# A change to a kernel

A Trainium2 kernel in raw Bass. Each change is traced through the code before it is run; then its result is given, and at the end why.

## The inputs

From the reference program:

~~~python
kernel_name = 'mk_macaron_d1_jaxref_r8_032874'
_drawn_inputs = setup_inputs
def setup_inputs(seed: int=0):
    np.random.seed(seed)
    _w = jnp.asarray
    def _L0_attn_setup():
        import jax, jax.numpy as jnp
        import numpy as np
        BATCH, SEQ, D_MODEL, N_HEADS, D_HEAD = (2, 256, 256, 16, 128)
        ATTN_SCALE = np.sqrt(D_HEAD).astype(np.float32)
        IGNORE = jnp.float32(-100000.0)
        key = jax.random.key(seed)
        ks = jax.random.split(key, 5)
        init = 1.0 / np.sqrt(D_MODEL)
        return {'x': jax.random.normal(ks[0], (BATCH, SEQ, D_MODEL), jnp.float32), 'W_Q': jax.random.normal(ks[1], (N_HEADS, D_MODEL, D_HEAD), jnp.float32) * init, 'W_K': jax.random.normal(ks[2], (N_HEADS, D_MODEL, D_HEAD), jnp.float32) * init, 'W_V': jax.random.normal(ks[3], (N_HEADS, D_MODEL, D_HEAD), jnp.float32) * init, 'W_O': jax.random.normal(ks[4], (N_HEADS, D_HEAD, D_MODEL), jnp.float32) * init, 'b_Q': jnp.zeros((N_HEADS, D_HEAD), jnp.float32), 'b_K': jnp.zeros((N_HEADS, D_HEAD), jnp.float32), 'b_V': jnp.zeros((N_HEADS, D_HEAD), jnp.float32), 'b_O': jnp.zeros((D_MODEL,), jnp.float32)}
    _L0_attn_in = _L0_attn_setup()
    def _L0_ffn_setup():
        import jax, jax.numpy as jnp
        import numpy as np
        H = 256
        E = 8
        TOP_K = 2
        I_MOE = 176
        I_SH = 704
        BS, NT = (2, 64)
        key = jax.random.key(seed)
        ks = jax.random.split(key, 7)
        s = lambda d: (1.0 / np.sqrt(d)).astype(np.float32)
        return {'hidden_states': jax.random.normal(ks[0], (BS, NT, H), jnp.float32), 'gate_w': jax.random.normal(ks[1], (E, H), jnp.float32) * s(H), 'w1': jax.random.normal(ks[2], (E, 2 * I_MOE, H), jnp.float32) * s(H), 'w2': jax.random.normal(ks[3], (E, H, I_MOE), jnp.float32) * s(I_MOE), 'shared_gate_up_w': jax.random.normal(ks[4], (2 * I_SH, H), jnp.float32) * s(H), 'shared_down_w': jax.random.normal(ks[5], (H, I_SH), jnp.float32) * s(I_SH), 'shared_gate_w': jax.random.normal(ks[6], (1, H), jnp.float32) * s(H)}
    _L0_ffn_in = _L0_ffn_setup()
    _d = {'L0_attn_x': _L0_attn_in['x'], 'L0_attn_W_Q': _L0_attn_in['W_Q'], 'L0_attn_W_K': _L0_attn_in['W_K'], 'L0_attn_W_V': _L0_attn_in['W_V'], 'L0_attn_W_O': _L0_attn_in['W_O'], 'L0_attn_b_Q': _L0_attn_in['b_Q'], 'L0_attn_b_K': _L0_attn_in['b_K'], 'L0_attn_b_V': _L0_attn_in['b_V'], 'L0_attn_b_O': _L0_attn_in['b_O'], 'L0_ffn_gate_w': _L0_ffn_in['gate_w'], 'L0_ffn_w1': _L0_ffn_in['w1'], 'L0_ffn_w2': _L0_ffn_in['w2'], 'L0_ffn_shared_gate_up_w': _L0_ffn_in['shared_gate_up_w'], 'L0_ffn_shared_down_w': _L0_ffn_in['shared_down_w'], 'L0_ffn_shared_gate_w': _L0_ffn_in['shared_gate_w']}
    _x0 = _d['L0_attn_x']
    _d['L0_attn_x'] = jax.random.normal(jax.random.fold_in(jax.random.key(seed), 1), (4, 256, 256), dtype=_x0.dtype)
    del _x0
    return _d
def setup_inputs(seed=0):
    import zlib
    import numpy as np
    out = dict(_drawn_inputs(seed))
    spreads = {'L0_attn_b_Q': (0.0, 0.1),
     'L0_attn_b_K': (0.0, 0.1),
     'L0_attn_b_V': (0.0, 0.1),
     'L0_attn_b_O': (0.0, 0.1)}
    factors = {}
    for name, (base, spread) in spreads.items():
        noise = np.random.default_rng([zlib.crc32(name.encode()), seed]).standard_normal(out[name].shape)
        drawn = base * np.exp(spread * noise) if base else spread * noise
        out[name] = jnp.asarray(drawn.astype(out[name].dtype))
    for name, factor in factors.items():
        out[name] = (out[name] * factor).astype(out[name].dtype)
    return out
~~~

## The kernel

This version passes the check below. Parts that the changes do not touch are left out, as marked.

~~~python
import numpy as np
import concourse.bass as bass
from concourse import mybir
from contextlib import ExitStack
FP32 = mybir.dt.float32
FP32R = mybir.dt.float32r
BF16 = mybir.dt.bfloat16
I32 = mybir.dt.int32
ALU = mybir.AluOpType
ACT = mybir.ActivationFunctionType
AX = mybir.AxisListType
P = 128
BATCH, SEQ, D = 4, 256, 256
TOK = BATCH * SEQ
NT = TOK // P
KD = D // P
HALF = 512
# ... lines 18 to 28 stand in the diff
NG = NE + 1
NH, DH = 16, 128
NP = NH // 2
NM = TOP_K * NT + NE - 1
# ... lines 33 to 38 stand in the diff
YR = 6
NST = 4
NIN = 8
EPS = 1e-5
IGNORE = -100000.0
BIG = 3.0e38
INV_SCALE = 1.0 / float(np.sqrt(np.float32(DH)))
# ... lines 46 to 56 left out
C_ID = 0
# ... lines 58 to 92 left out
def macaron(nc, x_in, consts, wgate, wgu, wd, w1, w2, wqkv, wo, bqkv, bo, out):
    ctx = ExitStack()
    with ctx:
        def sbuf(name, shape, dt=FP32, stack=ctx):
            return stack.enter_context(nc.sbuf_tensor(name, shape, dt))
        def sem(name):
            return ctx.enter_context(nc.semaphore(name))
# ... lines 100 to 105 left out
        xT_h = sbuf("xT_h", [P, KD, TOK], FP32R)
        xT_l = sbuf("xT_l", [P, KD, TOK], FP32R)
        wg_h = sbuf("wg_h", [P, KD, P], FP32R)
        wg_l = sbuf("wg_l", [P, KD, P], FP32R)
# ... lines 110 to 112 left out
        wgu_h, wd_h, w1_h, area_h = weights("h", FP32R, ctx)
        with ExitStack() as raw_stack:
            wgu_r, wd_r, w1_r, area_r = weights("r", FP32, raw_stack)
        wgu_l, wd_l, w1_l, area_l = weights("l", FP32R, ctx)
        rank_w = sbuf("rank_w", [P, 2, P], BF16)
# ... lines 118 to 121 left out
        bank = [ctx.enter_context(nc.psum_tensor(f"bank{b}", [P, HALF], FP32)) for b in range(8)]
        ident = cst[:, C_ID:C_ID + P]
# ... lines 124 to 141 left out
        s_proj = sem("a_proj")
# ... lines 143 to 145 left out
        def attn_w(t, kind):
            if kind == "w":
                return t[:, 0:QKV].rearrange("p (t k e) -> p t k e", t=3, k=KD)
            if kind == "z":
                return t[:, QKV:QKV + 2 * TOK].rearrange("p (h n) -> p h n", h=2)
            return t[:, QKV + 2 * TOK:QKV + 2 * TOK + 2 * D].rearrange("p (h n) -> p h n", h=2)
        def split_matmuls(pe, psum, lhs, rhs, first, last):
# ... lines 153 to 158 stand in the diff
                          start=True, stop=True)
        def norm_sems(tag):
            return {n: sem(f"{n}_{tag}") for n in ("stats", "mv", "rstd", "xn", "xt", "xth", "xtl")}
        def norm_stat(dve, s, j):
            dve.bn_stats(stats[:, j, :], x_res[:, j, :]).then_inc(s["stats"], 1)
        def norm_aggr(dve, s, half):
# ... lines 165 to 171 left out
        def norm_rstd(pool, s, half):
            js = slice(half * HT, (half + 1) * HT)
            pool.wait_ge(s["mv"], (half + 1) * HT)
            pool.tensor_tensor(rstd[:, js], mv[:, js, 1], power[:, 0, :], ALU.add).then_inc(s["rstd"], 1)
            pool.wait_ge(s["rstd"], 2 * half + 1)
            pool.tensor_tensor(rstd[:, js], rstd[:, js], power[:, 1, :], ALU.pow).then_inc(s["rstd"], 1)
        def norm_apply(dve, s, half):
            dve.wait_ge(s["rstd"], 2 * half + 2)
            for j in range(half * HT, (half + 1) * HT):
                dve.tensor_scalar(xn[:, j, :], x_res[:, j, :], mv[:, j, 0:1], rstd[:, j:j + 1],
                                  ALU.subtract, ALU.mult).then_inc(s["xn"], 1)
# ... lines 183 to 190 left out
        def norm_high(act, s, half, banks):
            for k in range(KD):
                act.wait_ge(s["xt"], KD * half + k + 1)
                act.activation(xT_h[:, k, half * HALF:(half + 1) * HALF], bank[banks[k]][:, :],
                               ACT.Copy).then_inc(s["xth"], 1)
        def norm_low(dve, s, half, banks):
            cols = slice(half * HALF, (half + 1) * HALF)
            for k in range(KD):
                dve.wait_ge(s["xth"], KD * half + k + 1)
                dve.tensor_tensor(xT_l[:, k, cols], bank[banks[k]][:, :], xT_h[:, k, cols].bitcast(FP32),
                                  ALU.subtract).then_inc(s["xtl"], 1)
        def norm_wait(pe, s, half):
            pe.wait_ge(s["xth"], KD * (half + 1))
            pe.wait_ge(s["xtl"], KD * (half + 1))
        norm1, norm2, norm3 = norm_sems("norm1"), norm_sems("norm2"), norm_sems("norm3")
        def ffn(tag, first, n, after):
            y_in, in_uses = list(y_before), list(in_before)
            loc = ExitStack()
# ... lines 209 to 217 stand in the diff
                hs = [sb(f"hs{b}", [P, HALF]) for b in range(2)]
                hT_h = sb("hT_h", [P, SC, HALF], FP32R)
                hT_l = sb("hT_l", [P, SC, HALF], FP32R)
                rows = sb("rows", [P, 4, D])
# ... lines 222 to 224 left out
                assert len(ye) == YR
                xeT_h = [sb(f"xeT_h{b}", [P, KD * P], FP32R) for b in range(2)]
                xeT_l = [sb(f"xeT_l{b}", [P, KD * P], FP32R) for b in range(2)]
                row_hot = rows[:, :, :].rearrange("p a b -> p (a b)").bitcast(BF16).rearrange("p (a b) -> p a b", b=P)
                assert row_hot.shape[1] == TOK // P * TOP_K
                token_hot = sb("token_hot", [P, TOP_K * NT, 2, NM], BF16)
                slot_row = sb("slot_row", [P, TOP_K * NT], I32)
                slot_tile = sb("slot_tile", [P, TOP_K * NT], I32)
# ... lines 233 to 240 stand in the diff
                sel = sb("sel", [P, TOP_K, NT, NE])
                tok_f = sel[:, :, :, :].rearrange("p t a b -> p (t a b)")[:, 0:NM]
                assigned = sb("assigned", [P, NT + 1, NE], BF16)
# ... lines 244 to 247 left out
                assert NT == NE
# ... lines 249 to 252 left out
                slot_f = sb("slot_f", [P, TOP_K * NT])
                slot_i = sb("slot_i", [P, TOP_K * NT], I32)
# ... lines 255 to 294 left out
                s_th = sem(f"s_th_{tag}")
                s_thh = sem(f"s_thh_{tag}")
                s_thl = sem(f"s_thl_{tag}")
                s_ed = sem(f"s_ed_{tag}")
                s_ye = sem(f"s_ye_{tag}")
                s_add = s_adds[tag]
                s_out = None if first else sem("s_out")
# ... lines 302 to 331 left out
                def job_high(act, q):
                    _, raw, high, _ = jobs[q]
                    act.wait_ge(s_in[q % NIN], 16 * (in_uses[q % NIN] + q // NIN + 1))
                    act.activation(flat(high), flat(raw), ACT.Copy).then_inc(s_wh, 1)
                def job_low(eng, q, done):
                    _, raw, high, low = jobs[q]
                    eng.wait_ge(s_wh, q + 1)
                    eng.tensor_tensor(flat(low), flat(raw), flat(high).bitcast(FP32), ALU.subtract).then_inc(done, 1)
# ... lines 340 to 350 left out
                def attention_high(act, t):
# ... lines 352 to 354 left out
                    act.activation(area_h[:, cols], w_raw[:, cols], ACT.Copy).then_inc(s_qh, 2)
# ... lines 356 to 362 left out
                def run_sp(sp):
# ... lines 364 to 370 left out
                    for q, (src, raw, _, _) in enumerate(jobs):
                        if not first and q == 0:
                            sp.wait_ge(s_proj, PROJ * NP)
# ... lines 374 to 441 left out
                def run_act(act):
# ... lines 443 to 445 left out
                    if first:
                        act.wait_ge(s_gate_in, 16)
                        act.activation(flat(wg_h[:, :, :]), wg_raw, ACT.Copy).then_inc(s_gh, 1)
# ... lines 449 to 451 left out
                    def logits_out(half):
                        act.wait_ge(s_lgt, half + 1)
                        for a in range(2):
                            act.activation(lgT[2 * half + a][0:NG, :], bank[6][0:NG, a * D:(a + 1) * D],
                                           ACT.Copy).then_inc(s_lgt_sb, 1)
# ... lines 457 to 465 left out
                    def shared_high(c):
# ... lines 467 to 469 left out
                        product = shared_product(c)
                        act.activation(hT_h[0:product.shape[0], c % SC, :], product, ACT.Copy).then_inc(s_hh, 1)
                    def tile_high(m, b):
                        act.wait_ge(s_tx, m + 1)
                        act.activation(xeT_h[b][:, :], bank[b][:, 0:KD * P], ACT.Copy).then_inc(s_txh, 1)
# ... lines 475 to 509 left out
                    shared_high(8)
                    shared_silu(9)
                    tile_high(0, 0)
                    shared_high(9)
# ... lines 514 to 520 stand in the diff
                    def tile_out(m, b):
                        act.wait_ge(s_ed, m + 1)
                        if m >= YR:
                            act.wait_ge(s_yst[m % YR], 16 * ring_uses(m, YR))
                        act.activation(ye[m % YR][:, :], bank[6 + b][:, 0:D], ACT.Copy).then_inc(s_ye, 1)
# ... lines 526 to 542 left out
                def run_dve(dve):
# ... lines 544 to 551 left out
                    def route():
# ... lines 553 to 559 left out
                        link(dve.scalar_tensor_tensor(dl[:, :, :], sel[:, 0], -BIG, dl[:, :, :], ALU.mult, ALU.add))
                        link(dve.tensor_reduce(best2[:, :], dl[:, :, :], op=ALU.max, axis=AX.X))
                        assert steps[0] == R1
# ... lines 563 to 566 left out
                        dve.tensor_tensor(assigned[:, 0:NT, :], sel[:, 0], sel[:, 1], ALU.add).then_inc(s_assigned, 1)
                    def shared_mul(c):
                        dve.wait_ge(s_silu, c + 1)
                        product = shared_product(c)
                        dve.tensor_tensor(product, hs[c % 2][0:product.shape[0], :], product,
                                          ALU.mult).then_inc(s_hm, 1)
                    def shared_low(c):
# ... lines 574 to 580 stand in the diff
                        dve.scalar_tensor_tensor(x_res[:, j, :], bank[6 + j % 2][:, 0:D], gates_r[:, 1, j:j + 1],
                                                 x_res[:, j, :], ALU.mult, ALU.add).then_inc(s_dnv, 1)
                    def slots():
                        dve.wait_ge(s_rank, 1)
# ... lines 585 to 588 left out
                        link(dve.tensor_reduce(tiles_of[:, :], cmp[:, :, :], op=ALU.add, axis=AX.X))
# ... lines 590 to 592 left out
                        link(dve.tensor_reduce(base[:, :], cmp[:, :, :], op=ALU.add, axis=AX.X))
                        link(dve.scalar_tensor_tensor(slot[:, :, :],
                                                      base[:, :].unsqueeze(1).to_broadcast([P, NT, NE]), float(P),
                                                      rank[:, 0:NT, :], ALU.mult, ALU.add))
# ... lines 597 to 600 left out
                        dve.tensor_reduce(slot_f[:, :], sel[:, :, :, :].rearrange("p t a b -> p (t a) b"),
                                          op=ALU.add, axis=AX.X).then_inc(s_route, 1)
# ... lines 603 to 649 left out
                    def tile_low(m, b):
                        dve.wait_ge(s_txh, m + 1)
                        dve.tensor_tensor(xeT_l[b][:, :], bank[b][:, 0:KD * P], xeT_h[b][:, :].bitcast(FP32),
                                          ALU.subtract).then_inc(s_txl, 1)
# ... lines 654 to 656 left out
                    if first:
# ... lines 658 to 666 left out
                        dve.tensor_tensor(flat(wg_l[:, :, :]), wg_raw, flat(wg_h[:, :, :]).bitcast(FP32),
                                          ALU.subtract).then_inc(s_gl, 1)
# ... lines 669 to 717 left out
                    lows_of("out3")
                    shared_mul(9)
                    tile_low(0, 0)
# ... lines 721 to 727 stand in the diff
                        dve.tensor_tensor(he[b][:, :], he[b][:, :], bank[2 + b][:, IM:2 * IM],
                                          ALU.mult).then_inc(s_em, 1)
                    tile_low(1, 1)
# ... lines 731 to 744 left out
                    def add(h):
                        a, t = divmod(h, TOP_K)
                        for j in (2 * a, 2 * a + 1):
                            if t == 0:
                                dve.wait_ge(s_y[Y_BUF[j]], y_count(j))
                            else:
                                dve.wait_ge(s_add, pair_added(j) - 4 + j % 2 + 1)
                            w = gates_r[:, 0, j:j + 1] if t == 0 else cw2[:, j:j + 1]
                            dve.scalar_tensor_tensor(x_res[:, j, :], y_buf(j)[:, t, :], w, x_res[:, j, :],
                                                     ALU.mult, ALU.add).then_inc(s_add, 1)
                    dve.wait_ge(s_dnv, NT // 2)
                    for c in range(SC + AHEAD, 2 * SC):
                        shared_mul(c)
                        shared_low(c)
                    for a in range(2):
                        for h in range(TOP_K * a, TOP_K * (a + 1)):
                            add(h)
                        if after:
                            dve.wait_ge(s_add, 2 * TOP_K * (a + 1))
# ... lines 764 to 769 left out
                        norm_aggr(dve, after, 0)
                    dve.wait_ge(s_dnv, NT // 2 + 2)
                    for h in range(NT // 2, NT // 2 + TOP_K):
# ... lines 773 to 782 stand in the diff
                def run_pe(pe):
                    if first:
                        pe.wait_ge(s_zero, 1)
                        some = token_hot[:, :, :, :].rearrange("p a b c -> p (a b c)")
                        for _ in range(WARM[0]):
                            pe.matmul(bank[7][:, :], some[:, 0:P], some[:, 0:HALF], start=True, stop=True)
                        pe.wait_ge(s_cst, 16)
# ... lines 790 to 807 stand in the diff
                        if first and c < SC - 1:
                            pe.wait_ge(s_wh, c + 1)
                            wait_low(pe, c)
                        toks = slice(half * HALF, (half + 1) * HALF)
                        for g in range(2 if ch < SC - 1 else 1):
                            if g and between:
                                between()
                            if not first and c == 0 and g == 0:
                                pe.wait_ge(s_ov, BATCH * NP)
                            if c >= 2 and g == 0 and (c - 2) % SC < SC - 1:
# ... lines 818 to 820 left out
                            for k in range(KD):
                                at = ch * CH + (g * KD + k) * P
                                last = split_matmuls(pe, bank[2 * (c % 2) + g][:, :],
                                                     (wgu_h[:, at:at + P], wgu_l[:, at:at + P]),
                                                     (xT_h[:, k, toks], xT_l[:, k, toks]), k == 0, k == KD - 1)
                        last.then_inc(s_up, 1)
                    def shared_down(half, pair):
                        j0 = 4 * half + 2 * pair
                        for cs in (range(SC - 1), range(SC - 1, SC)):
                            for j in (j0, j0 + 1):
                                if pair and cs[0] == 0:
                                    pe.wait_ge(s_dnv, j - 1)
                                toks = slice((j % 4) * P, (j % 4 + 1) * P)
                                for c in cs:
# ... lines 835 to 845 stand in the diff
                        pe.wait_ge(s_lgt_sb, 4)
                        for j in range(NT):
                            last = pe.transpose(bank[4][:, j * NG:(j + 1) * NG],
                                                lgT[j // 2][0:NG, (j % 2) * P:(j % 2 + 1) * P],
                                                cst[0:NG, C_ID:C_ID + NG])
                        last.then_inc(s_logits, 1)
                    def ranks():
                        pe.wait_ge(s_rw, 2 if first else 1)
                        pe.wait_ge(s_assigned, 1)
                        pe.matmul(bank[5][:, 0:(NT + 1) * NE], rank_w[:, 0, :],
                                  assigned[:, :, :].rearrange("p a b -> p (a b)"), start=True, stop=False)
                        for j in range(NT):
                            last = pe.matmul(bank[5][:, (j + 1) * NE:(NT + 1) * NE], rank_w[:, 1, :],
                                             assigned[:, j, :].unsqueeze(1).to_broadcast([P, NT - j, NE]),
                                             start=False, stop=j == NT - 1)
                        last.then_inc(s_rank, 1)
                    def slot_tokens():
                        pe.wait_ge(s_hot, 3)
                        for q in range(TOP_K * NT):
                            last = pe.matmul(bank[5][:, 0:2 * NM], row_hot[:, q, :],
                                             token_hot[:, q, :, :].rearrange("p a b -> p (a b)"),
                                             start=q == 0, stop=q == TOP_K * NT - 1)
                        last.then_inc(s_inv, 1)
                    def tile_in(r, b, q=0):
                        pe.wait_ge(s_xe[r % XR], 16 * (ring_uses(r, XR) + q + 1))
                        for k in range(KD):
                            last = pe.transpose(bank[b][:, k * P:(k + 1) * P],
                                                xe[r % XR][:, k * P:(k + 1) * P], ident)
                        last.then_inc(s_tx, 1)
# ... lines 875 to 879 left out
                    norm_wait(pe, n, 1)
# ... lines 881 to 897 left out
                    def next_experts(m):
                        pe.reg_mov(e_down, e_turn)
                        pe.reg_mov(e_turn, e_up)
                        pe.reg_load(e_up, tile_e[0:1, bass.ds(m, 1)])
                    def up(m, b):
# ... lines 903 to 905 left out
                        for k in range(KD):
                            part = slice(k * P, (k + 1) * P)
                            last = split_matmuls(pe, bank[2 + b][:, 0:2 * IM],
                                                 (xeT_h[b][:, part], xeT_l[b][:, part]),
                                                 (w1_h[:, e, k, :], w1_l[:, e, k, :]), k == 0, k == KD - 1)
# ... lines 911 to 934 stand in the diff
                        inner_turn(m - 1, 1 - b)
                        down(m - 2, b, guard)
# ... lines 937 to 944 stand in the diff
                        wait_low(pe, early + NE - 1)
                    pe.wait_ge(s_expert, 1)
                    for reg in (e_up, e_turn):
                        pe.reg_load(reg, tile_e[0:1, 0:1])
                    up(0, 0)
                    next_experts(1)
                    tile_in(2, 0)
                    pe.wait_ge(s_hl, SC + AHEAD)
                    up(1, 1)
                    next_experts(2)
# ... lines 955 to 986 left out
        def attention():
            loc = ExitStack()
            with loc:
                def sb(name, shape, dt=FP32):
                    return sbuf(f"{name}_a", shape, dt, loc)
                w_h, zT_h, wo_h = [attn_w(area_h, kind) for kind in "wzo"]
                w_l, zT_l, wo_l = [attn_w(area_l, kind) for kind in "wzo"]
# ... lines 994 to 1021 left out
                U = 2 * BATCH
                ORDER = ("A0 A1 A3 A2 O3 V0 S0 S1 B0 S2 V1 T0 S3 V2 B3 T1 M0 B1 B2 T2 M1 S4 T3 M2 S5 S6 "
# ... lines 1024 to 1029 left out
                BANKED = [item for item in ORDER if item[0] in "ABVO"]
                BANK = {item: at % 2 for at, item in enumerate(BANKED)}
# ... lines 1032 to 1037 left out
                def run_sp(sp):
                    sp.wait_ge(n["xt"], KD)
# ... lines 1040 to 1048 left out
                def run_pool(pool):
# ... lines 1050 to 1053 left out
                    def split_qkv(i, c):
# ... lines 1055 to 1057 left out
                        pool.wait_ge(s_proj, PROJ * (i - 1) + last_use)
                        cols = slice(c * PIECE, (c + 1) * PIECE)
                        pool.tensor_tensor(w_flat(w_h)[:, cols], w_raw[:, cols], zero.to_broadcast([P, PIECE]),
                                           ALU.add).then_inc(s_qh, 1)
# ... lines 1062 to 1067 left out
                    def out_bias():
                        pool.wait_ge(s_bo, 16)
                        pool.wait_ge(n["xn"], NT)
                        for bt in range(BATCH):
                            r = x_res[:, 2 * bt:2 * bt + 2, :]
                            pool.tensor_tensor(r, r, bo_sb[:, :].unsqueeze(1).to_broadcast([P, 2, D]),
                                               ALU.add).then_inc(s_bo, 1)
                    def split_out(i, more):
# ... lines 1076 to 1078 left out
                        pool.tensor_tensor(o_flat(wo_h), wo_raw, zero.to_broadcast([P, 2 * D]),
                                           ALU.add).then_inc(s_woh, 1)
                        pool.wait_ge(s_woh, i + 1)
                        pool.tensor_tensor(o_flat(wo_l), wo_raw, o_flat(wo_h).bitcast(FP32),
                                           ALU.subtract).then_inc(s_wol, 1)
# ... lines 1084 to 1115 left out
                def run_act(act):
                    def proj(i, item):
                        act.wait_ge(s_proj, PROJ * i + PROJECTED.index(item) + 1)
                        src = bank[BANK[item]][:, :]
                        x = int(item[1])
                        if item[0] == "V":
                            act.activation(proj_out(item), src, ACT.Copy).then_inc(s_pa, 1)
# ... lines 1123 to 1131 left out
                    def turned(i, u):
                        act.wait_ge(s_pt, U * i + u + 1)
                        act.activation(pT[u % 2][:, :], bank[5 + u % 2][:, 0:3 * P], ACT.Copy).then_inc(s_ptv, 1)
# ... lines 1135 to 1153 left out
                def run_dve(dve):
                    dve.wait_ge(s_adds["f0"], TOP_K * NT)
# ... lines 1156 to 1159 left out
                    def proj(i, item):
                        dve.wait_ge(s_proj, PROJ * i + PROJECTED.index(item) + 1)
# ... lines 1162 to 1165 left out
                        else:
                            dve.tensor_scalar(proj_out(item), src, bias[:, x // 2, x % 2:x % 2 + 1], None,
                                              ALU.add).then_inc(s_pv, 1)
                    def masked(i, u):
                        b = u % NS
                        at = U * i + u
                        dve.wait_ge(s_sc, at + 1)
                        dve.scalar_tensor_tensor(s[b][:, :], bank[3 + u % 2][:, 0:3 * P], -INV_SCALE,
                                                 cst[:, C_MASK:C_MASK + 3 * P], ALU.mult, ALU.max).then_inc(s_sm, 1)
                        dve.wait_ge(s_sm, at + 1)
# ... lines 1176 to 1182 left out
                    def z_low(i, u):
# ... lines 1184 to 1186 left out
                        dve.scalar_tensor_tensor(zT_l[:, h, cols], bank[ZB[u % 2]][:, 0:SEQ],
                                                 bias[:, 2, h:h + 1], zT_h[:, h, cols].bitcast(FP32),
                                                 ALU.add, ALU.subtract).then_inc(s_zl, 1)
                    def added(i, bt):
                        dve.wait_ge(s_o, BATCH * i + bt + 1)
                        r = x_res[:, 2 * bt:2 * bt + 2, :].rearrange("p a b -> p (a b)")
                        dve.tensor_tensor(r, r, bank[BANK[f"O{bt}"]][:, :], ALU.add).then_inc(s_ov, 1)
# ... lines 1194 to 1226 left out
                def run_pe(pe):
                    def bank_free(i, item, fresh):
                        at = BANKED.index(item)
# ... lines 1230 to 1244 left out
                    def proj(i, item, fresh):
                        kind, x = item[0], int(item[1])
                        b = bank[BANK[item]]
                        bank_free(i, item, fresh)
                        if kind == "V":
                            for j in range(2):
                                toks = slice((2 * x + j) * P, (2 * x + j + 1) * P)
                                for k in range(KD):
                                    last = split_matmuls(pe, b[:, j * 2 * DH:(j + 1) * 2 * DH],
                                                         (xT_h[:, k, toks], xT_l[:, k, toks]),
                                                         (w_h[:, 2, k, :], w_l[:, 2, k, :]), k == 0, k == KD - 1)
                        else:
                            t, h, half = x // 2, x % 2, "AB".index(kind)
                            toks = slice(half * HALF, (half + 1) * HALF)
                            w = slice(h * DH, (h + 1) * DH)
                            for k in range(KD):
# ... lines 1261 to 1266 stand in the diff
                        if u == 0:
                            projected(i, "A0", "A1", "A2", "A3")
                        if u == U // 2:
# ... lines 1270 to 1277 left out
                    def turn(i, u):
# ... lines 1279 to 1281 left out
                        for c in range(3):
                            last = pe.transpose(bank[5 + u % 2][:, c * P:(c + 1) * P],
                                                s[u % NS][:, c * P:(c + 1) * P], ident)
                        last.then_inc(s_pt, 1)
# ... lines 1286 to 1300 left out
                    def project(i, bt, fresh=False, end=False):
# ... lines 1302 to 1305 left out
                        if end:
                            assert BANKED[-2] == "O1" and BANK["O1"] == BANK["O3"]
                            pe.wait_ge(s_ov, BATCH * i + 2)
                        else:
                            bank_free(i + (bt == BATCH - 1), f"O{bt}", fresh)
                        for j in range(2):
                            toks = slice((2 * bt + j) * P, (2 * bt + j + 1) * P)
                            for h in range(2):
                                last = split_matmuls(pe, bank[BANK[f"O{bt}"]][:, j * D:(j + 1) * D],
                                                     (zT_h[:, h, toks], zT_l[:, h, toks]),
                                                     (wo_h[:, h, :], wo_l[:, h, :]), h == 0, h == 1)
# ... lines 1317 to 1323 stand in the diff
                            if fresh and item == "B0":
                                norm_wait(pe, n, 1)
                            if item == "V0":
                                pe.wait_ge(s_ql, 2 * i + 2)
                            if kind in "ABV":
                                proj(i, item, fresh)
                            elif item == "O3":
                                if not fresh:
# ... lines 1332 to 1338 stand in the diff
                    norm_turn(pe, norm3, 0, (3, 4))
                    project(NP - 1, BATCH - 1, end=True)
            return run_sp, run_pool, run_act, run_dve, run_pe
# ... lines 1342 to 1363 left out
def kernel(**inputs):
    import concourse.bacc as bacc
    from concourse.bass_utils import run_bass_kernel_spmd
    def chunks(w, rows, p):
        w = w.reshape(*w.shape[:-2], rows // p, p, w.shape[-1])
        return np.moveaxis(w, -2, 0)
    a = {k.removeprefix("L0_"): np.asarray(v) for k, v in inputs.items()}
    gu = a["ffn_shared_gate_up_w"].reshape(2, ISH, KD, P)
    whole = (SC - 1) * P
# ... lines 1373 to 1379 stand in the diff
        return w.transpose(0, 3, 2, 1, 4)
    arrays = {
        "x_in": chunks(a["attn_x"].reshape(TOK, D), TOK, P),
        "consts": constants(),
        "wgate": chunks(gate.T, D, P).reshape(P, KD * P),
# ... lines 1385 to 1391 stand in the diff
        "bo": a["attn_b_O"],
    }
    nc = bacc.Bacc("TRN2", target_bir_lowering=False, num_devices=1)
    ins, aps = {}, {}
    for name, arr in arrays.items():
        arr = np.ascontiguousarray(arr)
        ins[f"in_{name}"] = arr
        aps[name] = nc.dram_tensor(f"in_{name}", arr.shape, mybir.dt.from_np(arr.dtype), kind="ExternalInput").ap()
    aps["out"] = nc.dram_tensor("out_0", (P, NT, D), FP32, kind="ExternalOutput").ap()
    macaron(nc, **aps)
    r = run_bass_kernel_spmd(nc, [ins], core_ids=[0])
    return r.results[0]["out_0"].reshape(P, NT, D).transpose(1, 0, 2).reshape(BATCH, SEQ, D)
~~~

## The check

Each version is built for the chip and then run in the instruction-level simulator with its race detector on. The run must end, and the outputs must be finite and agree with the reference within bounds. A version can fail by a data race, a semaphore race, a deadlock, NaN or inf, wrong values, a read of memory that it has not written, or a refusal by the build. The simulator fills memory that was never written with NaN and refuses most reads of bytes that still belong to an earlier tile.

## Change 1, to the kernel above

~~~diff
--- before.py
+++ after.py
@@ -18,11 +18,11 @@
 NE = 8
 TOP_K = 2
 IM = 176
-IC = IM // 2
 ISH = 704
 SC = -(-ISH // P)
 LASTW = ISH - (SC - 1) * P
 assert 2 * LASTW == P
+I1, I2 = IM - LASTW, LASTW
 CH = 2 * KD * P
 WGU = 2 * KD * ISH
 STW = 3 * D
@@ -33,6 +33,7 @@
 VOID = -(-NM // NT) * NT
 AHEAD = 4
 WARM = (24, 4, 8)
+ENTRY = {True: (10, 24), False: (0, 8)}
 STEPS = 6
 OUT_LAG = 9
 XR = 6
@@ -153,6 +154,9 @@
             pe.matmul(psum, lhs[0], rhs[0], start=first, stop=False)
             pe.matmul(psum, lhs[0], rhs[1], start=False, stop=False)
             return pe.matmul(psum, lhs[1], rhs[0], start=False, stop=last)
+        def stacked_matmuls(pe, psum, both, high, low):
+            pe.matmul(psum, both, high, start=False, stop=False)
+            return pe.matmul(psum, both, low, start=False, stop=True)
         def keep_warm(pe, b, count):
             for _ in range(count):
                 pe.matmul(bank[b][:, 0:2 * P], rank_w[:, 0, :], rank_w[:, :, :].rearrange("p a b -> p (a b)"),
@@ -209,9 +213,9 @@
             with loc:
                 def sb(name, shape, dt=FP32):
                     return sbuf(f"{name}_{tag}", shape, dt, loc)
-                w2_h = area_h[0:IC, :].rearrange("p (e c d) -> p e c d", e=NE, c=2)
-                w2_l = area_l[0:IC, :].rearrange("p (e c d) -> p e c d", e=NE, c=2)
-                w2_r = area_r[0:IC, :].rearrange("p (e c d) -> p e c d", e=NE, c=2)
+                w2_h = area_h[:, :].rearrange("p (e c d) -> p e c d", e=NE, c=2)
+                w2_l = area_l[:, :].rearrange("p (e c d) -> p e c d", e=NE, c=2)
+                w2_r = area_r[:, :].rearrange("p (e c d) -> p e c d", e=NE, c=2)
                 wg_tile = sb("wg_tile", [P, max(KD * P, TOP_K * NT * NM)])
                 wg_raw = wg_tile[:, 0:KD * P]
                 tile_hot = wg_tile[:, 0:TOP_K * NT * NM].rearrange("p (a b) -> p a b", b=NM)
@@ -233,8 +237,8 @@
                 place = sb("place", [P, NM], I32)
                 tok_i = sb("tok_i", [P, NM], I32)
                 he = [sb(f"he{b}", [P, IM]) for b in range(2)]
-                heT_h = [sb(f"heT_h{b}", [IC, 2 * P], FP32R) for b in range(2)]
-                heT_l = [sb(f"heT_l{b}", [IC, 2 * P], FP32R) for b in range(2)]
+                heT_h = [sb(f"heT_h{b}", [P, 2 * P], FP32R) for b in range(2)]
+                heT_l = [sb(f"heT_l{b}", [I1, P], FP32R) for b in range(2)]
                 lg = sb("lg", [P, NT, NG])
                 dl = sb("dl", [P, NT, NE])
                 sc = sb("sc", [P, NT, NE])
@@ -514,7 +518,7 @@
                     tile_high(1, 1)
                     def inner_high(m, b):
                         act.wait_ge(s_th, m + 1)
-                        act.activation(heT_h[b][:, :], bank[4 + b][0:IC, 0:2 * P], ACT.Copy).then_inc(s_thh, 1)
+                        act.activation(heT_h[b][:, :], bank[4 + b][:, 0:2 * P], ACT.Copy).then_inc(s_thh, 1)
                     def inner_silu(m, b):
                         act.wait_ge(s_eu, m + 1)
                         act.activation(he[b][:, :], bank[2 + b][:, 0:IM], ACT.Silu).then_inc(s_es, 1)
@@ -574,7 +578,8 @@
                         dve.wait_ge(s_hh, c + 1)
                         product = shared_product(c)
                         w = product.shape[0]
-                        dve.tensor_tensor(hT_l[0:w, c % SC, :], product, hT_h[0:w, c % SC, :].bitcast(FP32),
+                        low = hT_l[:, c % SC, :] if w == P else hT_h[P - w:P, c % SC, :]
+                        dve.tensor_tensor(low, product, hT_h[0:w, c % SC, :].bitcast(FP32),
                                           ALU.subtract).then_inc(s_hl, 1)
                     def shared_out(j):
                         dve.wait_ge(s_dn, j + 1)
@@ -721,7 +726,9 @@
                     shared_low(9)
                     def inner_low(m, b):
                         dve.wait_ge(s_thh, m + 1)
-                        dve.tensor_tensor(heT_l[b][:, :], bank[4 + b][0:IC, 0:2 * P], heT_h[b][:, :].bitcast(FP32),
+                        dve.tensor_tensor(heT_h[b][0:I2, P:2 * P], bank[4 + b][I2:P, P:2 * P],
+                                          heT_h[b][I2:P, P:2 * P].bitcast(FP32), ALU.subtract).then_inc(s_thl, 1)
+                        dve.tensor_tensor(heT_l[b][:, :], bank[4 + b][0:I1, 0:P], heT_h[b][0:I1, 0:P].bitcast(FP32),
                                           ALU.subtract).then_inc(s_thl, 1)
                     def inner_mul(m, b):
                         dve.wait_ge(s_es, m + 1)
@@ -773,10 +780,10 @@
                         add(h)
                     if after:
                         norm_apply(dve, after, 0)
-                    for h in range(NT // 2 + TOP_K, NT):
-                        add(h)
+                    add(NT - 2)
                     if after:
                         norm_low(dve, after, 0, (4, 5))
+                    add(NT - 1)
                     dve.wait_ge(s_add, TOP_K * NT)
                     for j in (NT - 2, NT - 1):
                         shared_out(j)
@@ -790,18 +797,22 @@
                         norm_turn(pe, n, 0, (0, 1))
                         for _ in range(WARM[1]):
                             pe.matmul(bank[7][:, :], some[:, 0:P], some[:, 0:HALF], start=True, stop=True)
-                        norm_wait(pe, n, 0)
                         pe.wait_ge(s_gh, 1)
                         pe.wait_ge(s_gl, 1)
-                    else:
-                        norm_wait(pe, n, 0)
                     def logits(half):
                         if half:
                             pe.wait_ge(s_lgt_sb, 2)
                         toks = slice(half * HALF, (half + 1) * HALF)
                         for k in range(KD):
-                            last = split_matmuls(pe, bank[6][:, :], (wg_h[:, k, :], wg_l[:, k, :]),
-                                                 (xT_h[:, k, toks], xT_l[:, k, toks]), k == 0, k == KD - 1)
+                            if half == 0:
+                                pe.wait_ge(n["xth"], k + 1)
+                            pe.matmul(bank[6][:, :], wg_h[:, k, :], xT_h[:, k, toks], start=k == 0, stop=False)
+                            pe.matmul(bank[6][:, :], wg_l[:, k, :], xT_h[:, k, toks], start=False, stop=False)
+                        for k in range(KD):
+                            if half == 0:
+                                pe.wait_ge(n["xtl"], k + 1)
+                            last = pe.matmul(bank[6][:, :], wg_h[:, k, :], xT_l[:, k, toks],
+                                             start=False, stop=k == KD - 1)
                         last.then_inc(s_lgt, 1)
                     def shared_up(c, between=None):
                         half, ch = divmod(c, SC)
@@ -835,11 +846,13 @@
                                     if j == 4 * half:
                                         pe.wait_ge(s_hh, SC * half + c + 1)
                                         pe.wait_ge(s_hl, SC * half + c + 1)
-                                    w = P if c < SC - 1 else LASTW
-                                    last = split_matmuls(pe, bank[6 + j % 2][:, 0:D],
-                                                         (hT_h[0:w, c, toks], hT_l[0:w, c, toks]),
-                                                         (wd_h[0:w, c, :], wd_l[0:w, c, :]),
-                                                         c == 0, c == SC - 1)
+                                    y = bank[6 + j % 2][:, 0:D]
+                                    if c < SC - 1:
+                                        split_matmuls(pe, y, (hT_h[:, c, toks], hT_l[:, c, toks]),
+                                                      (wd_h[:, c, :], wd_l[:, c, :]), c == 0, False)
+                                    else:
+                                        last = stacked_matmuls(pe, y, hT_h[:, c, toks],
+                                                               wd_h[:, c, :], wd_l[:, c, :])
                                 if c == SC - 1:
                                     last.then_inc(s_dn, 1)
                     def route_turn():
@@ -911,24 +924,22 @@
                         last.then_inc(s_eu, 1)
                     def inner_turn(m, b):
                         pe.wait_ge(s_em, m + 1)
-                        for c in range(2):
-                            last = pe.transpose(bank[4 + b][0:IC, c * P:(c + 1) * P],
-                                                he[b][:, c * IC:(c + 1) * IC], ident)
-                        last.then_inc(s_th, 1)
+                        pe.transpose(bank[4 + b][:, 0:P], he[b][:, 0:P], ident)
+                        pe.transpose(bank[4 + b][:, P:2 * P],
+                                     he[b][:, IM - P:IM], ident).then_inc(s_th, 1)
                     def down(m, b, guard=True, more=True):
                         e = expert(e_down)
                         pe.wait_ge(s_thh, m + 1)
-                        pe.wait_ge(s_thl, m + 1)
+                        pe.wait_ge(s_thl, 2 * (m + 1))
                         if guard:
                             pe.wait_ge(s_ye, m - 1)
-                        for c in range(2):
-                            part = slice(c * P, (c + 1) * P)
-                            last = split_matmuls(pe, bank[6 + b][:, 0:D],
-                                                 (heT_h[b][:, part], heT_l[b][:, part]),
-                                                 (w2_h[:, e, c, :], w2_l[:, e, c, :]), c == 0, c == 1)
-                            if c == 0 and more:
-                                next_experts(m + 3)
-                        last.then_inc(s_ed, 1)
+                        y = bank[6 + b][:, 0:D]
+                        split_matmuls(pe, y, (heT_h[b][0:I1, 0:P], heT_l[b][:, :]),
+                                      (w2_h[0:I1, e, 0, :], w2_l[0:I1, e, 0, :]), True, False)
+                        if more:
+                            next_experts(m + 3)
+                        stacked_matmuls(pe, y, heT_h[b][:, P:2 * P],
+                                        w2_h[:, e, 1, :], w2_l[:, e, 1, :]).then_inc(s_ed, 1)
                     def step(m, r, b, guard=True, q=0):
                         tile_in(r + 1, 1 - b, q)
                         up(m, b)
@@ -937,8 +948,10 @@
                     assert AHEAD == 4
                     pe.wait_ge(s_silu, SC + AHEAD - 1)
                     tile_in(0, 0)
+                    keep_warm(pe, 4, ENTRY[first][0])
                     pe.wait_ge(s_hl, SC + AHEAD - 1)
                     tile_in(1, 1)
+                    keep_warm(pe, 4, ENTRY[first][1])
                     pe.wait_ge(s_silu, SC + AHEAD)
                     if first:
                         pe.wait_ge(s_wh, early + NE)
@@ -1261,6 +1274,22 @@
                                 last = split_matmuls(pe, b[:, :], (w_h[:, t, k, w], w_l[:, t, k, w]),
                                                      (xT_h[:, k, toks], xT_l[:, k, toks]), k == 0, k == KD - 1)
                         last.then_inc(s_proj, 1)
+                    def first_two():
+                        assert ORDER[:2] == ["A0", "A1"] and BANK["A0"] != BANK["A1"]
+                        toks = slice(0, HALF)
+                        for h in range(2):
+                            w, b = slice(h * DH, (h + 1) * DH), bank[BANK[f"A{h}"]]
+                            for k in range(KD):
+                                pe.wait_ge(n["xth"], k + 1)
+                                pe.matmul(b[:, :], w_h[:, 0, k, w], xT_h[:, k, toks], start=k == 0, stop=False)
+                                pe.matmul(b[:, :], w_l[:, 0, k, w], xT_h[:, k, toks], start=False, stop=False)
+                        for h in range(2):
+                            w, b = slice(h * DH, (h + 1) * DH), bank[BANK[f"A{h}"]]
+                            for k in range(KD):
+                                pe.wait_ge(n["xtl"], k + 1)
+                                last = pe.matmul(b[:, :], w_h[:, 0, k, w], xT_l[:, k, toks],
+                                                 start=False, stop=k == KD - 1)
+                            last.then_inc(s_proj, 1)
                     def scores(i, u):
                         bt, h = unit(u)
                         b = bank[3 + u % 2]
@@ -1317,7 +1346,9 @@
                         last.then_inc(s_o, 1)
                     def body(i, fresh):
                         pe.wait_ge(s_ql, 2 * i + 1)
-                        for item in ORDER:
+                        if fresh:
+                            first_two()
+                        for item in ORDER[2:] if fresh else ORDER:
                             kind, x = item[0], int(item[1])
                             if fresh and item == "V0":
                                 norm_turn(pe, n, 1, (5, 6))
@@ -1332,7 +1363,6 @@
                                     project(i - 1, x)
                             else:
                                 {"S": scores, "T": turn, "M": mix, "O": project}[kind](i, x)
-                    norm_wait(pe, n, 0)
                     body(0, True)
                     with pe.Fori(1, NP) as i:
                         body(i, False)
@@ -1373,7 +1403,10 @@
     gu = np.concatenate([
         gu[:, :whole].reshape(2, SC - 1, P, KD, P).transpose(4, 1, 0, 3, 2).reshape(P, -1),
         gu[::-1, whole:].transpose(3, 2, 0, 1).reshape(P, -1)], 1)
-    dn = np.concatenate([a["ffn_shared_down_w"], np.zeros((D, SC * P - ISH), np.float32)], 1)
+    dn = np.concatenate([a["ffn_shared_down_w"], a["ffn_shared_down_w"][:, whole:]], 1)
+    w2 = a["ffn_w2"].transpose(0, 2, 1)
+    w2 = np.stack([np.concatenate([w2[:, :I1], np.zeros((NE, P - I1, D), np.float32)], 1),
+                   np.concatenate([w2[:, I1:], w2[:, I1:]], 1)], 1)
     gate = np.concatenate([a["ffn_gate_w"], a["ffn_shared_gate_w"], np.zeros((P - NG, D), np.float32)], 0)
     def heads(w):
         w = w.reshape(NP, 2, KD, P, DH)
@@ -1385,7 +1418,7 @@
         "wgu": gu,
         "wd": chunks(dn.T, SC * P, P),
         "w1": chunks(a["ffn_w1"].transpose(0, 2, 1), D, P),
-        "w2": chunks(a["ffn_w2"].transpose(0, 2, 1), IM, IC),
+        "w2": w2.transpose(2, 0, 1, 3),
         "wqkv": np.stack([heads(a[f"attn_W_{t}"]) for t in "QKV"], 2).reshape(NP, P, -1),
         "wo": a["attn_W_O"].reshape(NP, 2, DH, D).transpose(0, 2, 1, 3).reshape(NP, P, 2 * D),
         "bqkv": np.stack([a[f"attn_b_{t}"].T for t in "QKV"], 1),
~~~

### Trace

1. The hunks, in order.
- Constants: `IC` goes; `I1, I2 = IM - LASTW, LASTW`; `ENTRY` is added.
- `stacked_matmuls`: two matmuls, both `start=False`.
- `w2_h/l/r` views grow from 88 to 128 partitions.
- `heT_h` becomes [128, 256], `heT_l` becomes [I1, 128].
- `inner_high` copies all partitions of `bank[4 + b]`.
- `shared_low` writes the last chunk's low part into `hT_h[P - w:P]`.
- `inner_low` becomes two subtracts, each adding 1 to `s_thl`.
- `add(NT - 1)` moves behind `norm_low`.
- `norm_wait(pe, n, 0)` goes; `logits` waits per k; bank 6.
- `shared_down` stacks the last chunk; banks 6, 7.
- `inner_turn`, `down`: new transposes, `s_thl` target doubled.
- Two `keep_warm(pe, 4, ...)` calls.
- `first_two` replaces A0, A1 on the fresh trip; attention's `norm_wait` goes.
- Host layouts of `dn` and `w2`.

2. Numbers. SC = 6, LASTW = 704 − 640 = 64, I1 = 112, I2 = 64, NM = 16 + 8 − 1 = 23.

3. Do the expert operands cover all 176 inner rows once? The first transpose puts rows 0–127 on partitions 0–127, columns 0–127. The second reads `he[b][:, 48:176]`, so partitions 64–127 hold rows 112–175. `inner_high` copies both blocks, all written. The first subtract puts the low part of rows 112–175 on partitions 0–63, over the unneeded rows 48–111. Host chunk 0 is `w2[:, :I1]` plus 16 zero rows; chunk 1 is rows 112–175 twice. The split matmuls use partitions 0–111; the stacked pair gives (low + high) × (`w2_h` + `w2_l`). The transposed host array is (128, 8, 2, 256), matching the view. The arithmetic agrees.

4. Shared last chunk. For c = 5 and 11, w = 64: ScalarE writes `hT_h[0:64, 5]`, VectorE writes `hT_h[64:128, 5]` after `s_hh >= c + 1`. `dn` repeats columns 640–703, so `wd` chunk 5 holds those rows on both halves. `shared_down` waits for `s_hh` and `s_hl` at `SC * half + c + 1` before reading. The overwrite at c = 11 follows `shared_high(11)`, whose guards are in lines left out. Both halves are written before the read.

5. Are the shifted subtracts legal? In `inner_low` both inputs start at partition 64 and the output at 0; in `shared_low` inputs start at 0 and the output at 64. The Trainium skill, VectorE: DVE Perf Modes, states that the back end compares start partitions of the SBUF inputs, and its held rule treats the output quadrant separately. Each subtract has one SBUF input and one PSUM input. How a 64-partition shift is routed, the Trainium skill does not say, so a build risk remains open. Inside the first subtract, read (64–127) and write (0–63) are disjoint, and the second reads columns 0–127 only.

6. `s_thl` counts. m = 0 raises it to 2, `down` needs 2; m = 11 needs 24; m = 22 needs 46. Other waits on `s_thl` could sit in lines left out. Is `heT_h[b]` refilled too early? `inner_high(m + 2)` waits for `s_th >= m + 3`, raised by a transpose issued after `down(m)`, since a step runs `inner_turn(m - 1)` then `down(m - 2)`. The Trainium skill, TensorE: Matmul & The Clock Gate, states that matmuls start and end in program order. The same chain keeps `inner_turn(m + 2)` off `bank[4 + b]` until both subtracts of m have finished.

7. Accumulation flags. `down` opens with `start=True` and ends in the stacked pair, all on 128 output partitions. `shared_down` alternates j0 and j0 + 1 in banks 6 and 7, separate zero regions, and `last` is set at c = 5 before its increment. `logits` has one start at k = 0. `first_two` keeps two groups open in banks 0 and 1, with the assert that they differ.

8. Removed `norm_wait` in the FFN. `logits(0)` waits `xth` 1, 2 then `xtl` 1, 2, the final values being KD = 2 as before. The call order of `logits` and `shared_up` is left out; every printed wait is carried over.

9. Removed `norm_wait` in attention. `first_two` follows `s_ql >= 1`, then writes bank 0 after `xth >= 1` alone. For that norm, `norm_low(dve, after, 0, (4, 5))` reads banks 4 and 5, so no conflict there. But the old `xtl >= 2` also carried everything VectorE did before it. Bank 0 and 1 readers include `tile_high` and `tile_low`, whose results `up` consumed earlier on TensorE; `shared_silu`, `shared_high`, `shared_mul` and `shared_low` ended before `shared_down` passed its waits for `s_hh` and `s_hl`. `bank_free` for the fresh trip is left out. `s_proj` rises 1, 2 in the order A0, A1.

10. Moved `add(7)`. It updates `x_res` tiles 6 and 7 after `s_add >= pair_added(j) - 4 + j % 2 + 1`; `norm_low` touches neither. The number and order of `s_add` increments are unchanged. One link is lost: `xtl >= 2` no longer follows `add(7)`, which reads `y_buf` and `cw2`. Attention's VectorE waits `s_adds["f0"] >= 16`. Whether attention tiles written by other engines overlay those bytes rests on lines left out.

11. `keep_warm(pe, 4, ...)` writes `bank[4][:, 0:256]`, from `rank_w`, which `ranks` already waited for. Who last read bank 4? `route_turn` writes logits there; their reader precedes `s_assigned`, which `ranks` waits for. `shared_up` uses `bank[2 * (c % 2) + g]`, banks 0–3 only. For the second FFN, the entering norm used (3, 4) for half 0, ended by `xtl >= 2`; half 1 ended at `norm_wait(pe, n, 1)`. `ENTRY[False][0]` is 0 and emits nothing. The next writer, `inner_turn(0, 0)`, overwrites columns 0–255 in matmul order before `s_th` releases ScalarE. Any use of bank 4 by `shared_product` is left out; the printed lines give bank 4 no live reader here.

12. Wider `w2` views. `area_h` columns 0–4095 are the same; partitions 88–127 are now written too. Those columns hold attention weights and z on all 128 partitions, and any guard against attention's use covered instructions spanning every partition. `area_r` overlays `area_l`, since its stack closes first, with the same shape for both views. The zero rows make the raw load fill all 128 partitions, so the high copy reads nothing unwritten.

13. Space. `heT_h` stays 1024 bytes per partition, `heT_l` falls to 512; the total shrinks.

14. Weighing. No printed line yields a fault that is certain. The possible ones, by order met: a build refusal of the partition-shifted subtracts (step 5), then a race through the ordering lost in steps 9 and 10. The riskiest new access is VectorE's write into `heT_h[b][0:I2, P:2 * P]`, over ScalarE's copy; `dve.wait_ge(s_thh, m + 1)` closes it before and `pe.wait_ge(s_thl, 2 * (m + 1))` after. The version is expected to pass.

Verdict before the run: it passes the check (chance of passing: 66 in 100).

### Result

The version passed the check. It also gave the right result on a Trainium2 chip.

## Why change 1 passed

A near version failed with a data race:

~~~text
PsumBankConflict: PSUM bank conflict (core 0): Activation READ(bank0) and the earlier PE WRITE(bank0) both use PSUM bank 0, partitions 0-31, and nothing orders them: the earlier instruction is PE instruction #283 and engine Activation is only synchronized with PE instructions through #273.
Prior Instruction I-3019 :  PE Matmult out=[dt.float32@bank0_set+256:[[512, 128], [1, 256]]] in=[dt.bfloat16@rank_w_set:[[256, 128], [1, 256]], dt.bfloat16@rank_w_set:[[256, 128], [1, 128]]] start_tensor_calc=True stop_tensor_calc=True tile_size=(128, 128) tile_position=(0, 0) 
[cut]
~~~

From that version to this one:

~~~diff
--- before.py
+++ after.py
@@ -158,7 +158,7 @@
             pe.matmul(psum, both, high, start=False, stop=False)
             return pe.matmul(psum, both, low, start=False, stop=True)
-        def keep_warm(pe, b, count, at=0):
+        def keep_warm(pe, b, count):
             for _ in range(count):
-                pe.matmul(bank[b][:, at:at + 2 * P], rank_w[:, 0, :], rank_w[:, :, :].rearrange("p a b -> p (a b)"),
+                pe.matmul(bank[b][:, 0:2 * P], rank_w[:, 0, :], rank_w[:, :, :].rearrange("p a b -> p (a b)"),
                           start=True, stop=True)
         def norm_sems(tag):
@@ -949,8 +949,8 @@
                     pe.wait_ge(s_silu, SC + AHEAD - 1)
                     tile_in(0, 0)
-                    keep_warm(pe, 0, ENTRY[first][0], 2 * P)
+                    keep_warm(pe, 4, ENTRY[first][0])
                     pe.wait_ge(s_hl, SC + AHEAD - 1)
                     tile_in(1, 1)
-                    keep_warm(pe, 1, ENTRY[first][1], 2 * P)
+                    keep_warm(pe, 4, ENTRY[first][1])
                     pe.wait_ge(s_silu, SC + AHEAD)
                     if first:
~~~

The most fragile place is the pair of new `keep_warm` calls. `tile_in(0, 0)` raises `s_tx` on its last transpose, which releases `tile_high(0, 0)` to read `bank[b][:, 0:KD * P]`, columns 0–255 of bank 0, while TensorE runs on.

The near version called `keep_warm(pe, 0, ENTRY[first][0], 2 * P)`, writing columns 256–511 of that bank: the message's `bank0_set+256`, fed from `rank_w`. The message is cut before the reader, which is likely `tile_high(0, 0)`. Activation is synchronized through #273 and the write is #283; the gap of 10 matches `ENTRY[True][0]`, so #273 is likely that transpose.

The Trainium skill, PSUM — Partial Sum Buffer, gives the rule: two engines on one bank and quadrant at once collide even at disjoint columns. The message agrees.

This version calls `keep_warm(pe, 4, ...)` both times. The next printed reader of bank 4, `inner_high`, waits `s_th >= m + 1`, raised by an `inner_turn` transpose issued after the warm matmuls, and the Trainium skill, TensorE: Matmul & The Clock Gate, has matmuls end in program order. The earlier reader of the logits in bank 4 is in lines left out. The near version's second call, on bank 1 after `tile_in(1, 1)`, has the same shape, but the printed message does not report it.

The trace in hindsight. Step 11 decided it by asking who reads bank 4 around the warm matmuls, although step 14 named the write into `heT_h[b][0:I2, P:2 * P]` as riskiest instead.

Several steps rested on left-out lines or inference: step 4 (w = 64 from `shared_product`, the guards of `shared_high(11)`), step 8 (call order), step 9 (`bank_free`), step 10 (overlay of `y_buf` and `cw2`), step 11 (the logits' reader preceding `s_assigned`) and step 12 (`area_r` over `area_l`).

The build and the chip run settle step 5's doubt: the partition-shifted subtracts are accepted and give right values. The race detector reported nothing for the orderings lost in steps 9 and 10.

To carry over. When filler matmuls are added right after a TensorE instruction that raises a semaphore, list the PSUM banks that the released engines then read, and check the filler's bank against them. Disjoint columns of one bank and quadrant do not separate the two accesses.
